# A change to a kernel

A Trainium2 kernel in raw Bass. Each change is traced through the code before it is run; then its result is given, and at the end why.

## The inputs

From the reference program:

~~~python
kernel_name = 'mk_macaron_d1_jaxref_r8_6e2d94'
~~~

The reference program's inputs, by name, type and shape:

~~~text
L0_attn_x: float32 [1, 2048, 128]
L0_attn_norm1_w: float32 [128]
L0_attn_norm1_b: float32 [128]
L0_attn_norm2_w: float32 [128]
L0_attn_norm2_b: float32 [128]
L0_attn_wq: float32 [128, 128]
L0_attn_wk: float32 [128, 128]
L0_attn_wv: float32 [128, 128]
L0_attn_wo: float32 [128, 128]
L0_attn_w1: float32 [512, 128]
L0_attn_b1: float32 [512]
L0_attn_w2: float32 [128, 512]
L0_attn_b2: float32 [128]
L0_attn_ls1: float32 [128]
L0_attn_ls2: float32 [128]
L0_ffn_Wr: float32 [128, 8]
L0_ffn_Wu: float32 [7, 128, 512]
L0_ffn_Wg: float32 [7, 128, 512]
L0_ffn_Wd: float32 [7, 512, 128]
L0_ffn_Wu_s: float32 [128, 512]
L0_ffn_Wg_s: float32 [128, 512]
L0_ffn_Wd_s: float32 [512, 128]
~~~

## The kernel

This version passes the check below. Parts that the changes do not touch are left out, as marked.

~~~python
import numpy as np
import concourse.bass as bass
from concourse import mybir
from contextlib import ExitStack
fp32 = mybir.dt.float32
bf16 = mybir.dt.bfloat16
u32 = mybir.dt.uint32
i32 = mybir.dt.int32
ALU = mybir.AluOpType
ACT = mybir.ActivationFunctionType
AX = mybir.AxisListType
P = 128
D = 128
SEQ = 2048
NT = SEQ // P
CH = 4
NCH = NT // CH
HID = 512
HC = HID // P
NE = 8
NX = NE - 1
NS = (SEQ + NX * (P - 1)) // P
PAST = NS * P
EPS = 1e-5
HEADS = 16
HD = D // HEADS
WINDOW = 125
NEG = -1e30
class Chain:
    def __init__(self, eng, sem):
        self.eng, self.sem, self.n = eng, sem, 0
    def mark(self, ins):
        self.n += 1
        ins.then_inc(self.sem, 1)
        return self.n
    def link(self, ins):
        self.eng.wait_ge(self.sem, self.mark(ins))
class Consts:
    IDENT = 0
    BEFORE = IDENT + P
    IOTA8 = BEFORE + P
    KTILE = IOTA8 + NE
    ITILE = KTILE + NT
    HALF = ITILE + NS * (NX - 1)
    WIDTH = HALF + NT
# ... lines 46 to 65 left out
class SharedExpert:
    def __init__(self, nc, ctx, tag, W, hT, x_sb, lo, hi, pU, pG, pY, sg):
        def sem(name):
            return ctx.enter_context(nc.semaphore(f"{tag}_shared_{name}"))
        self.W, self.hT, self.x_sb, self.pU, self.pG, self.pY, self.sg = W, hT, x_sb, pU, pG, pY, sg
        self.lo, self.n, self.steps = lo, hi - lo, (hi - lo) * HC
        self.bufs = min(2, hi - lo)
        self.aT = ctx.enter_context(nc.sbuf_tensor(f"{tag}_shared_aT", [P, self.bufs * HC, 512], fp32))
        self.up_done = sem("up_done")
        self.silu_done = sem("silu_done")
        self.a_ready = sem("a_ready")
        self.down_done = sem("down_done")
        self.added = sem("added")
    def rows(self, c):
        return slice(512 * (self.lo + c), 512 * (self.lo + c) + 512)
    def pe_up(self, pe, k):
        c, j = divmod(k, HC)
        if k >= 2:
            pe.wait_ge(self.a_ready, k - 1)
        pe.matmul(self.pG[k % 2], self.W.Wgs[:, P * j:P * j + P], self.hT[:, self.rows(c)], start=True, stop=True)
        pe.matmul(self.pU[k % 2], self.W.Wus[:, P * j:P * j + P], self.hT[:, self.rows(c)], start=True,
                  stop=True).then_inc(self.up_done, 1)
    def pe_down(self, pe, c):
        pe.wait_ge(self.a_ready, HC * c + HC)
        if c >= 1:
            pe.wait_ge(self.added, c)
        b = HC * (c % self.bufs)
        for t in range(CH):
            for j in range(HC):
                last = pe.matmul(self.pY[:, P * t:P * t + P], self.aT[:, b + j, P * t:P * t + P], self.W.Wds[:, j, :],
                                 start=j == 0, stop=j == HC - 1)
        last.then_inc(self.down_done, 1)
    def act_silu(self, act, k):
        act.wait_ge(self.up_done, k + 1)
        if k >= 2:
            act.wait_ge(self.a_ready, k - 1)
        act.activation(self.sg[:, k % 2, :], self.pG[k % 2], ACT.Silu).then_inc(self.silu_done, 1)
    def dve_mult(self, dve, k):
        c, j = divmod(k, HC)
        dve.wait_ge(self.silu_done, k + 1)
        if c >= self.bufs:
            dve.wait_ge(self.down_done, c - self.bufs + 1)
        dve.tensor_tensor(self.aT[:, HC * (c % self.bufs) + j, :], self.pU[k % 2], self.sg[:, k % 2, :], ALU.mult
                          ).then_inc(self.a_ready, 1)
    def dve_add(self, dve, c):
        dve.wait_ge(self.down_done, c + 1)
        x = self.x_sb[:, CH * (self.lo + c):CH * (self.lo + c) + CH, :]
        dve.scalar_tensor_tensor(x, self.pY.rearrange("p (t d) -> p t d", d=D), 0.5, x, ALU.mult, ALU.add
                                 ).then_inc(self.added, 1)
FRONT = 2
FRONT_STEPS = HC * FRONT + 2
BACK = NCH - 1
GATHERED_AHEAD = 1
def gather_results(pool, C, z, gathered, g):
    for t in range(CH * g, CH * g + CH):
        pool.indirect_dma_start(z[:, t, :], None, C.ys_dram,
                                bass.IndirectOffsetOnAxis(C.get_at[:, t:t + 1], 0)).then_inc(gathered[g], 16)
def moe(nc, C, W, x_sb, z, tag, x_in, x_out):
    first = x_in is not None
    NORM_FROM = 0 if first else NCH - 1
    ctx = ExitStack()
    with ctx:
        def sb(name, shape, dt=fp32):
            return ctx.enter_context(nc.sbuf_tensor(f"{tag}_{name}", shape, dt))
        def sem(name):
            return ctx.enter_context(nc.semaphore(f"{tag}_{name}"))
        bank = [ctx.enter_context(nc.psum_tensor(f"{tag}_bank{k}", [P, 512], fp32)) for k in range(8)]
# ... lines 133 to 162 left out
        ys = sb("ys", [P, 4, D])
        shared = SharedExpert(nc, ctx, tag, W, hT, x_sb, 0, BACK if first else NCH, [b[:, :] for b in pU], [b[:, :] for b in pG],
                              pY[0][:, :], sg)
        s_x = [sem(f"x_loaded{g}") for g in range(NCH)]
        s_v = sem("dve_chain")
        s_vareps = sem("var_ready")
# ... lines 169 to 199 left out
        def _(sp):
            if first:
                for g in range(NCH):
                    sp.dma_start(x_sb[:, CH * g:CH * g + CH, :],
                                 x_in.rearrange("(t p) d -> p t d", p=P)[:, CH * g:CH * g + CH, :]
# ... lines 205 to 210 left out
            for i in range(NS):
                sp.wait_ge(e_y, i + 1)
                sp.dma_start(ys_rows[:, i, :], ys[:, i % 4, :]).then_inc(s_ys[i % 4], 16)
            if not first:
                out_rows = x_out.rearrange("(t p) d -> p t d", p=P)
                for g in range(NCH):
                    sp.wait_ge(combined, CH * (g + 1))
                    sp.dma_start(out_rows[:, CH * g:CH * g + CH, :], x_sb[:, CH * g:CH * g + CH, :]
                                 ).then_inc(s_out, 16)
                sp.wait_ge(s_out, 16 * NCH)
        @block.gpsimd
        def _(pool):
            pool.wait_ge(C.s_const, 16)
            for g in range(NORM_FROM, NCH):
                pool.wait_ge(s_vareps, g - NORM_FROM + 1)
                pool.tensor_tensor(rstd[:, CH * g:CH * g + CH], mv[:, CH * g:CH * g + CH, 1],
                                   C.c[:, Consts.HALF:Consts.HALF + CH], ALU.pow).then_inc(s_rstd, 1)
            if first:
                pool.wait_ge(C.s_zeroed, 16 * 2)
            pool.wait_ge(s_put_at, 1)
            for t in range(NT):
                pool.indirect_dma_start(C.hs_dram, bass.IndirectOffsetOnAxis(put_at[:, t:t + 1], 0),
                                        h[:, t, :], None).then_inc(s_scat, 16)
            for k in range(4):
                pool.wait_ge(s_ys[k], 16 * len(range(k, NS, 4)))
            for g in range(GATHERED_AHEAD if first else NCH):
                gather_results(pool, C, z, gathered, g)
        @block.scalar
        def _(act):
            if first:
                C.load_consts(act)
            def evac_hT(n):
                g = NORM_FROM + n
                act.wait_ge(s_tr, n + 1)
                act.activation(hT[:, 512 * g:512 * g + 512], [pX, pAT][g % 2][:, :], ACT.Copy).then_inc(s_hT, 1)
            if first:
                evac_hT(0)
                evac_hT(1)
                shared.act_silu(act, 0)
                evac_hT(2)
                shared.act_silu(act, 1)
                evac_hT(3)
            else:
                shared.act_silu(act, 0)
                evac_hT(0)
                shared.act_silu(act, 1)
            act.wait_ge(s_ex_in, 1)
            act.activation(ex[:, :, :], lg[:, :, :], ACT.Exp).then_inc(s_ex, 1)
            for k in range(2, FRONT_STEPS):
                shared.act_silu(act, k)
            def evac_xsT(i):
                act.wait_ge(e_tr, i + 1)
                act.activation(xsT[:, i % 2, :], pX[:, 0:P], ACT.Copy).then_inc(e_xsT, 1)
            def store_y(i):
                act.wait_ge(e_dn, i + 1)
                if i >= 4:
                    act.wait_ge(s_ys[i % 4], 16 * (i // 4))
                act.activation(ys[:, i % 4, :], pY[i % 2][:, 0:P], ACT.Copy).then_inc(e_y, 1)
            evac_xsT(0)
            evac_xsT(1)
            for i in range(NS):
                act.wait_ge(e_up, i + 1)
                if i >= 2:
                    act.wait_ge(e_a, i - 1)
                else:
                    act.wait_ge(shared.a_ready, FRONT_STEPS)
                act.activation(sg[:, i % 2, :], pG[i % 2][:, :], ACT.Silu).then_inc(e_silu, 1)
                if i >= 2:
                    store_y(i - 2)
                if i + 2 < NS:
                    evac_xsT(i + 2)
            store_y(NS - 2)
            store_y(NS - 1)
            act.wait_ge(e_a, NS)
            for k in range(FRONT_STEPS, shared.steps):
                shared.act_silu(act, k)
        @block.vector
        def _(dve):
            ch = Chain(dve, s_v)
            if first:
                C.make_consts(nc, dve)
            dve.memset(ones8[:, :], 1.0)
            dve.memset(onehot[:, NT, :], 0.0)
            def statistics(g):
                if first:
                    dve.wait_ge(s_x[g], 16)
                for t in range(CH * g, CH * g + CH):
                    last = dve.bn_stats(stats[:, t, :], x_sb[:, t, :])
                ch.link(last)
                for t in range(CH * g, CH * g + CH):
                    last = dve.bn_aggr(mv[:, t, :], stats[:, t, :])
                ch.link(last)
                dve.tensor_scalar(mv[:, CH * g:CH * g + CH, 1], mv[:, CH * g:CH * g + CH, 1], EPS, None,
                                  ALU.add).then_inc(s_vareps, 1)
            def normalize(g):
                dve.wait_ge(s_rstd, g - NORM_FROM + 1)
                for t in range(CH * g, CH * g + CH):
                    dve.tensor_scalar(h[:, t, :], x_sb[:, t, :], mv[:, t, 0:1], rstd[:, t:t + 1],
                                      ALU.subtract, ALU.mult).then_inc(s_h, 1)
            statistics(NORM_FROM)
            for g in range(NORM_FROM, NCH):
                if g + 1 < NCH:
                    statistics(g + 1)
                normalize(g)
            plog = pR[:, 0:NT * NE].rearrange("p (t e) -> p t e", e=NE)
            dve.wait_ge(s_lg, 1)
            ch.link(dve.tensor_reduce(top[:, :], plog, AX.X, ALU.max))
            dve.tensor_tensor(lg[:, :, :], plog, top[:, :].unsqueeze(2).to_broadcast([P, NT, NE]),
                              ALU.subtract).then_inc(s_ex_in, 1)
            dve.wait_ge(s_ex_in, 1)
            ch.link(dve.tensor_scalar(cnt[:, :, :].rearrange("p e t -> p (e t)"),
                                      lg[:, :, :].rearrange("p t e -> p (t e)"), 0.0, -float(NE),
                                      ALU.is_ge, ALU.mult))
            cand = cnt[:, :, :].rearrange("p e t -> p (e t)").rearrange("p (t e) -> p t e", e=NE)
            iota = C.c[:, Consts.IOTA8:Consts.IOTA8 + NE].unsqueeze(1).to_broadcast([P, NT, NE])
            ch.link(dve.tensor_tensor(cand, cand, iota, ALU.add))
            ch.link(dve.tensor_reduce(top[:, :], cand, AX.X, ALU.min))
            ch.link(dve.tensor_scalar(top[:, :], top[:, :], float(NE), None, ALU.add))
            dve.tensor_tensor(onehot[:, 0:NT, :], iota, top[:, :].unsqueeze(2).to_broadcast([P, NT, NE]),
                              ALU.is_equal).then_inc(s_oh, 1)
            dve.wait_ge(s_ex, 1)
            ch.link(dve.tensor_reduce(prob[:, :], ex[:, :, :], AX.X, ALU.add))
            ch.link(dve.reciprocal(prob[:, :], prob[:, :]))
            shared.dve_mult(dve, 0)
            shared.dve_mult(dve, 1)
            ranks = pR[:, 256:256 + (NT + 1) * NE].rearrange("p (t e) -> p t e", e=NE)
            dve.wait_ge(s_rank, 1)
            ch.link(dve.tensor_copy(tiles[:, :], ranks[:, NT, :]))
            ch.link(dve.tensor_tensor(cnt[:, :, :], tiles[:, :].unsqueeze(2).to_broadcast([P, NE, NT]),
                                      C.c[:, Consts.KTILE:Consts.KTILE + NT].unsqueeze(1).to_broadcast([P, NE, NT]),
                                      ALU.is_gt))
            ch.link(dve.tensor_reduce(tiles[:, :], cnt[:, :, :], AX.X, ALU.add))
            ch.link(dve.tensor_tensor_scan(ends[:, :], ones8[:, :], tiles[:, :], 0.0, ALU.mult, ALU.add))
            ch.link(dve.tensor_tensor(base[:, :], ends[:, :], tiles[:, :], ALU.subtract))
            ch.link(dve.tensor_scalar(base[:, :], base[:, :], float(P), None, ALU.mult))
            ch.link(dve.memset(base[:, NX:NE], float(PAST)))
            ch.link(dve.tensor_tensor(ex[:, :, :], ranks[:, 0:NT, :],
                                      base[:, :].unsqueeze(1).to_broadcast([P, NT, NE]), ALU.add))
            ch.link(dve.tensor_tensor(ex[:, :, :], ex[:, :, :], onehot[:, 0:NT, :], ALU.mult))
            ch.link(dve.tensor_reduce(slot[:, :], ex[:, :, :], AX.X, ALU.add))
            dve.tensor_copy(put_at[:, :], slot[:, :]).then_inc(s_put_at, 1)
            ch.link(dve.tensor_scalar(get_at[:, :], slot[:, :], float(PAST), None, ALU.min))
            ch.link(dve.tensor_tensor(past[:, :, :],
                                      C.c[0:1, Consts.ITILE:Consts.HALF].rearrange("p (i e) -> p i e", e=NX - 1),
                                      ends[0:1, 0:NX - 1].unsqueeze(1).to_broadcast([1, NS, NX - 1]), ALU.is_ge))
            ch.link(dve.tensor_reduce(eidf[:, :], past[:, :, :], AX.X, ALU.add))
            dve.tensor_copy(eid[:, :], eidf[:, :]).then_inc(s_eid, 1)
            for k in range(2, FRONT_STEPS):
                shared.dve_mult(dve, k)
                if k % HC == 2 and k > HC:
                    shared.dve_add(dve, k // HC - 1)
            shared.dve_add(dve, FRONT - 1)
            def evac_eT(i):
                dve.wait_ge(e_at, i + 1)
                dve.tensor_copy(eT[:, i % 2, :, :], pAT[:, :].rearrange("p (c r) -> p c r", r=P)).then_inc(e_eT, 1)
            for i in range(NS):
                if i >= 2:
                    evac_eT(i - 2)
                dve.wait_ge(e_silu, i + 1)
                dve.tensor_tensor(a[:, i % 2, :], pU[i % 2][:, :], sg[:, i % 2, :], ALU.mult).then_inc(e_a, 1)
            evac_eT(NS - 2)
            evac_eT(NS - 1)
            def combine(g):
                dve.wait_ge(gathered[g], 16 * CH)
                dve.wait_ge(shared.added, g + 1)
                for t in range(CH * g, CH * g + CH):
                    dve.scalar_tensor_tensor(x_sb[:, t, :], z[:, t, :], prob[:, t:t + 1], x_sb[:, t, :],
                                             ALU.mult, ALU.add).then_inc(combined, 1)
            for k in range(FRONT_STEPS, shared.steps):
                shared.dve_mult(dve, k)
                if not first and k == HC * NCH - 1:
                    combine(0)
                if k % HC == 2 and k > HC * (FRONT + 1):
                    shared.dve_add(dve, k // HC - 1)
            if not first:
                combine(1)
                combine(2)
            shared.dve_add(dve, shared.n - 1)
            if not first:
                combine(3)
        @block.tensor
        def _(pe):
            ident = C.c[:, Consts.IDENT:Consts.IDENT + P]
            if first:
                pe.wait_ge(C.s_const, 16)
                pe.wait_ge(C.s_bits, 3)
            def turn(n):
                g = NORM_FROM + n
                pe.wait_ge(s_h, CH * n + CH)
                if n >= 2:
                    pe.wait_ge(s_hT, n - 1)
                for j in range(CH):
                    last = pe.transpose([pX, pAT][g % 2][:, P * j:P * j + P], h[:, CH * g + j, :], ident)
                last.then_inc(s_tr, 1)
            def logits(g):
                if g >= NORM_FROM:
                    pe.wait_ge(s_hT, g - NORM_FROM + 1)
                for t in range(CH * g, CH * g + CH):
                    last = pe.matmul(pR[:, NE * t:NE * t + NE], hT[:, P * t:P * t + P], W.Wr[:, :],
                                     start=True, stop=True)
                if g == NCH - 1:
                    last.then_inc(s_lg, 1)
            if first:
                turn(0)
                turn(1)
                pe.wait_ge(C.s_w[0], 16)
                logits(0)
                pe.wait_ge(C.s_w[1], 16 * 3)
                shared.pe_up(pe, 0)
                turn(2)
                logits(1)
                shared.pe_up(pe, 1)
                turn(3)
                logits(2)
            else:
                shared.pe_up(pe, 0)
                for g in range(NCH - 1):
                    logits(g)
                turn(0)
                shared.pe_up(pe, 1)
            logits(NCH - 1)
            def rank():
                pe.wait_ge(s_oh, 1)
                R = pR[:, 256:256 + (NT + 1) * NE]
                pe.matmul(R, C.before[:, :], onehot[:, :, :].rearrange("p t e -> p (t e)"), start=True, stop=False)
                for s in range(NT):
                    last = pe.matmul(R[:, NE * (s + 1):].rearrange("p (t e) -> p t e", e=NE), C.ones[:, :],
                                     onehot[:, s, :].unsqueeze(1).to_broadcast([P, NT - s, NE]),
                                     start=False, stop=s == NT - 1)
                last.then_inc(s_rank, 1)
            rank()
            for k in range(2, FRONT_STEPS):
                shared.pe_up(pe, k)
                if k % HC == 1:
                    shared.pe_down(pe, k // HC - 1)
            def expert_transpose(i):
                for k, (lo, hi) in enumerate(load_parts):
                    if i == lo:
                        pe.wait_ge(s_xs[k], 16)
                if i >= 1:
                    pe.wait_ge(e_xsT, i)
                pe.transpose(pX[:, 0:P], xs[:, i, :], ident).then_inc(e_tr, 1)
            expert = []
            def load_experts():
                regs = [pe.alloc_register(f"{tag}_expert{i}") for i in range(NS)]
                pe.load(regs, eid[0:1, 0:NS])
                expert.extend(pe.snap(x, donate=True, min_val=0, max_val=NX - 1) for x in regs)
            def expert_up(i):
                e = expert[i]
                pe.wait_ge(e_xsT, i + 1)
                if i >= 2:
                    pe.wait_ge(e_a, i - 1)
                else:
                    pe.wait_ge(shared.a_ready, FRONT_STEPS - 1 + i)
                pe.matmul(pG[i % 2][:, :], xsT[:, i % 2, :], W.Wg[:, bass.ds(e * HID, HID)], start=True, stop=True)
                pe.matmul(pU[i % 2][:, :], xsT[:, i % 2, :], W.Wu[:, bass.ds(e * HID, HID)], start=True,
                          stop=True).then_inc(e_up, 1)
            def expert_aT(i):
                pe.wait_ge(e_a, i + 1)
                if i >= 1:
                    pe.wait_ge(e_eT, i)
                for c in range(HC):
                    last = pe.transpose(pAT[:, P * c:P * c + P], a[:, i % 2, P * c:P * c + P], ident)
                last.then_inc(e_at, 1)
            def expert_down(i):
                e = expert[i]
                pe.wait_ge(e_eT, i + 1)
                if i >= 2:
                    pe.wait_ge(e_y, i - 1)
                for c in range(HC):
                    last = pe.matmul(pY[i % 2][:, 0:P], eT[:, i % 2, c, :], W.Wd[:, bass.ds(e * HID + c * P, P)],
                                     start=c == 0, stop=c == HC - 1)
                last.then_inc(e_dn, 1)
            pe.wait_ge(s_eid, 1)
            load_experts()
            pe.wait_ge(shared.added, FRONT)
            if first:
                pe.wait_ge(C.s_w[2], 16 * 3)
            expert_transpose(0)
            expert_transpose(1)
# ... lines 491 to 499 left out
            expert_down(NS - 1)
            for k in range(FRONT_STEPS, shared.steps):
                shared.pe_up(pe, k)
                if k % HC == 1:
                    pe.wait_ge(e_y, NS)
# ... lines 505 to 523 left out
SH = 2
SPT = HEADS // SH
NK = NT * SPT
LAG = 16
VALUES_AFTER = 2
MAX_AT, V_AT = 10.5, 16.0
OUT_AT = (-1, 2, 3)
NORM2_AT = (5.0, 7.0, 9.5)
NORM_AT = (-14, -10, -7)
TURN_AT = (0, 0.2, 2.5, 2.5)
PROJ_AT = ((6, 7, 14, 15), (1.5, 2.5, 7, 8), (6, 7, 14, 15), (6, 7, 14, 15))
SPLIT_AT = ((9.2, 17.2, 0), (4.7, 10.2, 0), (9.2, 17.2, 0), (9.2, 17.2, 0))
MROW = HD * 6
Q_PARTS = (0, 0, 1, 1, 0, 2)
K_PARTS = (0, 1, 0, 1, 2, 0)
def attention_timeline():
# ... lines 540 to 544 left out
    for t in range(NT):
# ... lines 546 to 551 left out
        for s in range(3):
            ev.append((done + OUT_AT[s], 3, ("out", t, s)))
        if t % CH == CH - 1 and t < NT - 1:
            c = t // CH
            for s in range(2):
                ev.append((done + NORM2_AT[s], 3, ("norm", c, 3 + s)))
            ev.append((done + NORM2_AT[2], 3, ("turn2", c)))
    for c in range(NCH):
        base = SPT * CH * (c - 1)
        for s in range(3):
            ev.append((base + (NORM_AT[s] if c else s - 3), 3, ("norm", c, s)))
        ev.append((base + TURN_AT[c], 3, ("turn", c)))
        for s, at in enumerate(PROJ_AT[c]):
            ev.append((base + at, 3, ("proj", c, s)))
        for which in range(2):
# ... lines 567 to 570 left out
            free = base + LAG + 1 + SPT * which
            ev.append((max(ready, free) if c else base + 27 - 0.1 * which, 3, ("stack", c, which)))
    ev.sort(key=lambda e: e[:2])
    return [e[2] for e in ev]
def attention(nc, A, C, W, x_sb, z):
    ctx = ExitStack()
    with ctx:
        def sb(name, shape, dt=fp32):
            return ctx.enter_context(nc.sbuf_tensor(f"att_{name}", shape, dt))
        def sem(name):
            return ctx.enter_context(nc.semaphore(f"att_{name}"))
        pS = [ctx.enter_context(nc.psum_tensor(f"att_scores{k}", [P, SH, 2 * P], fp32)) for k in range(3)]
        pT = [ctx.enter_context(nc.psum_tensor(f"att_turned{k}", [P, SH, 2, P], fp32)) for k in range(3)]
        pO = ctx.enter_context(nc.psum_tensor("att_out", [P, 512], fp32))
        pM = ctx.enter_context(nc.psum_tensor("att_jobs", [P, 512], fp32))
        def flat_bank(p):
            return p[:, :, :].rearrange("p i k -> p (i k)") if len(p.shape) == 3 else \
                p[:, :, :, :].rearrange("p i s k -> p (i s k)")
        sg = sb("shared_sg", [P, 2, HID])
        shared = SharedExpert(nc, ctx, "att", W, C.hT, x_sb, BACK, NCH, [flat_bank(pS[0]), flat_bank(pS[1])],
                              [flat_bank(pT[0]), flat_bank(pT[1])], flat_bank(pS[2]), sg)
        proj_bank = {("proj", 0, 1): flat_bank(pT[2]), ("proj", 0, 2): pO[:, :]}
# ... lines 593 to 638 left out
        splits = {e: n for n, e in enumerate(e for e in timeline if e[0] == "split")}
        first = timeline.index(("scores", 0))
        early, main = timeline[:first], timeline[first:]
        STACKED = 16 * len(Q_PARTS)
        def split_part(eng, ch, c, which, i):
# ... lines 644 to 658 left out
        def walk(events, does):
            for e in events:
                if e[0] in does:
                    does[e[0]](*e[1:])
        block = ctx.enter_context(nc.Block())
        @block.sync
        def _(sp):
            def load_rotary(c):
                for k, name in enumerate(("cos_table", "sin_table")):
                    sp.dma_start(rot[:, c % 2, k, :], A[name][:, 512 * c:512 * c + 512]).then_inc(s_rot[c % 2], 16)
            stack_fill = A["stack_fill"].bitcast(bf16)
            def fill(k):
                zero = stack_fill[0:1, :].rearrange("a (h n) -> a h n", n=512)
                ones = stack_fill[1:2, :].rearrange("a (h n) -> a h n", n=512)
                rest = P - MROW - 3
                sp.dma_start(qs[MROW:P, k, :, :], zero.to_broadcast([P - MROW, HEADS, 512])).then_inc(s_fill[k], 16)
                sp.dma_start(ks[MROW:MROW + 3, :, k, :], ones.to_broadcast([3, HEADS, 512])).then_inc(s_fill[k], 16)
                sp.dma_start(ks[MROW + 3:P, :, k, :], zero.to_broadcast([rest, HEADS, 512])).then_inc(s_fill[k], 16)
            def stack(c, which):
                sp.wait_ge(s_split[which], c + 1)
                if c >= 2 and which == 0:
                    sp.wait_ge(s_T, SPT * CH * (c - 1))
                    zero = stack_fill[0:1, :].rearrange("a (h n) -> a h n", n=512)
                    sp.dma_start(qs[MROW:MROW + 3, c % 2, :, :], zero.to_broadcast([3, HEADS, 512])
                                 ).then_inc(s_fill[c % 2], 16)
                if c >= 2 and which == 1:
                    sp.wait_ge(s_T, SPT * (CH * (c - 1) + 1))
                to = qs[:, c % 2, :, :] if which == 0 else ks[:, :, c % 2, :]
                for m, k in enumerate((Q_PARTS, K_PARTS)[which]):
                    sp.dma_start(to[HD * m:HD * m + HD, :, :], split[which][:, k, :]).then_inc(s_stack[which], 16)
                if which == (c > 0) and c + 2 < NCH:
                    load_rotary(c + 2)
            def max_rows(t):
                c, j = divmod(t, CH)
                sp.wait_ge(s_free, job[("max_turn", t)] + 1)
                for k in range(3):
                    sp.dma_start(qs[MROW + k:MROW + k + 1, c % 2, :, P * j:P * j + P],
                                 mrows[HEADS * k:HEADS * k + HEADS, t % 2, :]).then_inc(s_mr[t % 2], 16)
# ... lines 697 to 705 left out
            def norm(c, s):
                if s in (2, 4):
                    return
                norms[0] += 1
                pool.wait_ge(s_var, norms[0])
                pool.tensor_tensor(rstd[:, CH * c:CH * c + CH], mv[:, CH * c:CH * c + CH, 1],
                                   C.c[:, Consts.HALF:Consts.HALF + CH], ALU.pow).then_inc(s_rstd, 1)
            def do_split(c, which, i):
                if (c, which) != (0, 1):
                    split_part(pool, ch, c, which, i)
            def max_split(t):
                pool.wait_ge(s_max, HEADS * (t + 1))
                m, (p1, p2, p3) = mx[:, t % 4, :], (mparts[:, t % 2, HEADS * k:HEADS * k + HEADS] for k in range(3))
                ch.link(pool.tensor_copy(p1, m))
                ch.link(pool.tensor_tensor(mrest[:, :], m, p1, ALU.subtract))
                ch.link(pool.tensor_copy(p2, mrest[:, :]))
                pool.tensor_tensor(p3, mrest[:, :], p2, ALU.subtract).then_inc(s_ms, 1)
# ... lines 723 to 730 left out
        def _(act):
            def turn(c):
                act.wait_ge(s_full, job[("turn", c)] + 1)
                act.activation(hT[:, 512 * c:512 * c + 512], pM[:, :], ACT.Identity,
                               scale=W.n1w[:, 0:1], bias=W.n1b[:, 0:1]).then_inc(s_free, 1)
            def v(t):
                act.wait_ge(s_full, job[("v", t)] + 1)
                if t >= 3:
                    act.wait_ge(s_PV, SPT * (t - 1))
                act.activation(va[:, t % 3, :, 0:HD], pM[:, 0:P].rearrange("p (h d) -> p h d", d=HD),
                               ACT.Copy).then_inc(s_free, 1)
            def max_turn(t):
                act.wait_ge(s_full, job[("max_turn", t)] + 1)
                if t >= 2:
                    act.wait_ge(s_mr[t % 2], 48 * (t // 2))
                act.activation(mrows[:, t % 2, :], pM[:, 0:P // 2].bitcast(bf16)[0:3 * HEADS, :], ACT.Copy
                               ).then_inc(s_free, 1)
            def out(t, s):
                if s == 0:
                    act.wait_ge(s_PV, SPT * (t + 1))
                    if t >= 1:
                        act.wait_ge(s_full, job[("out", t - 1, 0)] + 1)
                    act.activation(oT[:, :, :], pO[:, :].rearrange("p (s q) -> p s q", q=P), ACT.Copy
                                   ).then_inc(s_oe, 1)
                if s == 1:
                    act.wait_ge(s_full, job[("out", t, 1)] + 1)
                    act.activation(oo[:, :], pM[:, 0:P], ACT.Copy).then_inc(s_free, 1)
            def turned(k):
                act.wait_ge(s_T, k + 1)
                if k >= 4:
                    act.wait_ge(s_PV, k - 3)
                if k < SPT:
                    src, dst = pT[k % 3][:, :, 1, :], pt[:, k % 4, :, 1, :]
                else:
                    src, dst = pT[k % 3][:, :, :, :], pt[:, k % 4, :, :, :]
                act.activation(dst, src, ACT.Exp).then_inc(s_exp, 1)
            def turn2(c):
                act.wait_ge(s_full, job[("turn2", c)] + 1)
                act.activation(hT[:, 512 * c:512 * c + 512], pM[:, :], ACT.Identity,
                               scale=W.n2w[:, 0:1], bias=W.n2b[:, 0:1]).then_inc(s_free, 1)
            for k in range(HC):
                shared.act_silu(act, k)
            walk(early, {"turn": turn})
            act.wait_ge(s_va, 1)
# ... lines 775 to 777 left out
        def _(dve):
            ch = Chain(dve, s_v)
            norms = [0]
            def norm(c, s):
# ... lines 782 to 790 left out
                if s in (1, 2, 4):
                    dve.wait_ge(s_rstd, norms[0])
                    for t in range(lo, hi):
                        src, dst = (x_sb[:, t, :], z[:, t, :]) if s == 1 else (z[:, t, :], h[:, t, :])
                        last = dve.tensor_scalar(dst, src, mv[:, t, 0:1], rstd[:, t:t + 1],
                                                 ALU.subtract, ALU.mult)
# ... lines 797 to 800 left out
                if s == 3:
                    dve.wait_ge(s_free, job[("out", c * CH + CH - 1, 2)] + 1)
                src = x_sb if s == 0 else z
                for t in range(lo, hi):
                    last = dve.bn_stats(stats[:, t, :], src[:, t, :])
# ... lines 806 to 811 left out
            def proj(c, s):
                dve.wait_ge(s_full, job[("proj", c, s)] + 1)
                dve.wait_ge(s_rot[c % 2], 32 * (c // 2 + 1))
                if c >= 1:
                    dve.wait_ge(s_split[s // 2], c)
                src = proj_bank.get(("proj", c, s), pM[:, :])
                dve.scalar_tensor_tensor(part[:, s // 2, s % 2, :], src, HD ** -0.5 if s < 2 else 1.0,
                                         rot[:, c % 2, s % 2, :], ALU.mult, ALU.mult).then_inc(s_rope, 1)
                dve.wait_ge(s_rope, 4 * c + s + 1)
                dve.sem_inc(s_free, 1)
# ... lines 822 to 834 left out
            def scores(k):
                t = k // SPT
                dve.wait_ge(s_S, k + 1)
                for i in range(SH):
                    n = SH * k + i
                    head = n % HEADS
                    if n >= 4:
                        dve.wait_ge(s_max, n - 3)
                    if t >= 4 and head == 0:
                        dve.wait_ge(s_ms, t - 3)
                    keys = slice(0, 2 * P) if t else slice(P, 2 * P)
                    dve.tensor_tensor_reduce(junk[:, n % 4, keys], pS[k % 3][:, i, keys],
                                             C.masks32[:, keys], 1.0, -3e38, ALU.add, ALU.max,
                                             mx[:, t % 4, head:head + 1]).then_inc(s_max, 1)
            def do_split(c, which, i):
                if (c, which) == (0, 1):
                    split_part(dve, ch, c, which, i)
# ... lines 852 to 854 left out
            ch.link(dve.tensor_tensor(W.woT[:, :], W.woT[:, :], W.ls1[:, :], ALU.mult))
            shared.dve_mult(dve, 0)
            shared.dve_mult(dve, 1)
            norm(0, 0)
            shared.dve_mult(dve, 2)
            norm(0, 1)
            shared.dve_mult(dve, 3)
            norm(0, 2)
            rest = early[early.index(("norm", 0, 2)) + 1:]
# ... lines 864 to 870 left out
        def _(pe):
            ident = C.c[:, Consts.IDENT:Consts.IDENT + P]
            nth_norm = {}
            for e in timeline:
                if e[0] == "norm" and e[2] in (2, 4):
                    nth_norm[e[1], e[2]] = len(nth_norm) + 1
            def start(e):
                if e in proj_bank:
                    return
                if e == ("proj", 0, 3):
                    pe.wait_ge(s_free, job[("proj", 0, 0)] + 1)
                elif job[e] >= 1:
                    pe.wait_ge(s_free, job[e])
            def turn(c):
                start(("turn", c))
                pe.wait_ge(s_h, nth_norm[c, 2])
                for j in range(CH):
                    last = pe.transpose(pM[:, P * j:P * j + P], h[:, CH * c + j, :], ident)
                last.then_inc(s_full, 1)
            def turn2(c):
                start(("turn2", c))
                pe.wait_ge(s_h, nth_norm[c, 4])
                for j in range(CH):
                    last = pe.transpose(pM[:, P * j:P * j + P], h[:, CH * c + j, :], ident)
                last.then_inc(s_full, 1)
            def proj(c, s):
                start(("proj", c, s))
                pe.matmul(proj_bank.get(("proj", c, s), pM[:, :]), (W.wqT, W.wqrT, W.wkT, W.wkrT)[s][:, :], hT[:, 512 * c:512 * c + 512],
                          start=True, stop=True).then_inc(s_full, 1)
            def v(t):
                start(("v", t))
                pe.matmul(pM[:, 0:P], hT[:, P * t:P * t + P], W.wvT[:, :], start=True, stop=True
                          ).then_inc(s_full, 1)
            def max_turn(t):
                start(("max_turn", t))
                pe.wait_ge(s_ms, t + 1)
                pe.transpose(pM[:, 0:P // 2].bitcast(bf16)[0:3 * HEADS, :], mparts[:, t % 2, :], C.identb[:, :]
                             ).then_inc(s_full, 1)
            def out(t, s):
                start(("out", t, s))
                if s == 0:
                    pe.wait_ge(s_oe, t + 1)
                    for j in range(HEADS // 4):
                        last = pe.transpose(pM[:, P * j:P * j + P], oT[:, j, :], ident)
                    last.then_inc(s_full, 1)
                if s == 1:
                    pe.transpose(pM[:, 0:P], o[:, :], ident).then_inc(s_full, 1)
                if s == 2:
                    pe.matmul(pM[:, 0:P], oo[:, :], W.woT[:, :], start=True, stop=True).then_inc(s_full, 1)
            def key_tile(t):
                return slice(P * (t % (2 * CH)), P * (t % (2 * CH)) + P)
            def scores(k):
# ... lines 923 to 930 left out
                for i in range(SH):
# ... lines 932 to 935 left out
                    if t % (2 * CH):
                        last = pe.matmul(dst, q, keys[:, key_tile(t - 1).start:key_tile(t).stop], start=True, stop=True)
                    else:
                        if t:
                            pe.matmul(dst[:, 0:P], q, keys[:, key_tile(t - 1)], start=True, stop=True)
                        last = pe.matmul(dst[:, P:], q, keys[:, key_tile(t)], start=True, stop=True)
                last.then_inc(s_S, 1)
            def turned(k):
# ... lines 944 to 947 left out
                if k >= 3:
                    pe.wait_ge(s_exp, k - 2)
                sides = (0, 1) if t else (1,)
                dst = pT[k % 3]
                mask = C.masksT[:, :].rearrange("p (s q) -> p s q", q=P)[:, sides[0]:, :]
                pe.matmul(dst[:, :, sides[0]:, :], C.identb[:, :],
                          mask.unsqueeze(1).to_broadcast([P, SH, len(sides), P]), start=True, stop=False)
                for i in range(SH):
                    head = (SH * k + i) % HEADS
                    keys = ks[:, head, :, :].rearrange("p c n -> p (c n)")
                    for s in sides:
                        last = pe.matmul(dst[:, i, s, :], keys[:, key_tile(t - 1 + s)],
                                         qs[:, c % 2, head, P * j:P * j + P], start=False,
                                         stop=i == SH - 1 and s == 1)
                last.then_inc(s_T, 1)
            def values(k):
                t = k // SPT
                if k == 0:
                    pe.wait_ge(s_free, job[("v", 0)] + 1)
                if k % SPT == 0 and t >= 1:
                    pe.wait_ge(s_free, job[("v", t)] + 1)
                    pe.wait_ge(s_oe, t)
# ... lines 970 to 980 left out
            for k in range(HC):
                shared.pe_up(pe, k)
            pe.wait_ge(C.s_w2, 16 * C.N_W2)
            projected = early.index(("proj", 0, 3)) + 1
# ... lines 985 to 989 left out
def ffn(nc, C, W, x_sb, z):
    ctx = ExitStack()
    with ctx:
        def sb(name, shape, dt=fp32):
            return ctx.enter_context(nc.sbuf_tensor(f"ffn_{name}", shape, dt))
        def sem(name):
            return ctx.enter_context(nc.semaphore(f"ffn_{name}"))
        bank = [ctx.enter_context(nc.psum_tensor(f"ffn_bank{k}", [P, 512], fp32)) for k in range(8)]
# ... lines 998 to 1009 left out
        s_hT = sem("hT_ready")
        s_w = sem("w2_scaled")
        s_xz = sem("residual_ready")
        s_up = sem("up_done")
# ... lines 1014 to 1016 left out
        NK = NCH * HC
        norms = [NCH - 1] + list(range(NCH - 1))
        block = ctx.enter_context(nc.Block())
        @block.gpsimd
        def _(pool):
            ch = Chain(pool, s_p)
            def pow(n):
                lo = CH * norms[n]
                pool.wait_ge(s_var, n + 1)
                pool.tensor_tensor(rstd[:, lo:lo + CH], mv[:, lo:lo + CH, 1],
                                   C.c[:, Consts.HALF:Consts.HALF + CH], ALU.pow).then_inc(s_rstd, 1)
            def residual(g):
                xg = x_sb[:, CH * g:CH * g + CH, :]
                ch.link(pool.tensor_tensor(xg, xg, z[:, CH * g:CH * g + CH, :], ALU.add))
                pool.tensor_tensor(xg, xg, W.b2[:, :].unsqueeze(1).to_broadcast([P, CH, D]), ALU.add).then_inc(s_xz, 1)
# ... lines 1032 to 1041 left out
        def _(dve):
            ch = Chain(dve, s_v)
            def norm(n, src):
                layer_norm(dve, ch, src, stats, mv, h, s_var, s_rstd, rstd, CH * norms[n], CH * norms[n] + CH, n, s_h)
            norm(0, z)
            dve.tensor_tensor(W.w2T[:, :, :], W.w2T[:, :, :], W.ls2[:, :].unsqueeze(1).to_broadcast([P, HC, D]),
                              ALU.mult).then_inc(s_w, 1)
            for g in range(NCH):
                dve.wait_ge(s_dn, g + 1)
                dve.wait_ge(s_xz, g + 1)
                xg = x_sb[:, CH * g:CH * g + CH, :]
                dve.tensor_tensor(xg, pY[g % 2][:, :].rearrange("p (t d) -> p t d", d=D), xg, ALU.add).then_inc(s_add, 1)
                if g < NCH - 1:
                    dve.wait_ge(s_add, g + 1)
                    norm(g + 1, x_sb)
        @block.scalar
        def _(act):
            def turned(n):
                g = norms[n]
                act.wait_ge(s_tr, n + 1)
                if n == 0:
                    act.activation(hT[:, 512 * g:512 * g + 512], pT[n % 2][:, :], ACT.Identity,
                                   scale=W.n2w[:, 0:1], bias=W.n2b[:, 0:1]).then_inc(s_hT, 1)
                else:
                    act.activation(hT[:, 512 * g:512 * g + 512], pT[n % 2][:, :], ACT.Copy).then_inc(s_hT, 1)
            for k in range(NK):
# ... lines 1068 to 1072 left out
                if k == HC + 1:
                    turned(0)
                if g >= 2 and c == HC - 1:
                    turned(g - 1)
            turned(NCH - 1)
        @block.tensor
        def _(pe):
            ident = C.c[:, Consts.IDENT:Consts.IDENT + P]
            def turn(n):
                pe.wait_ge(s_h, CH * n + CH)
                if n >= 2:
                    pe.wait_ge(s_hT, n - 1)
                for j in range(CH):
                    last = pe.transpose(pT[n % 2][:, P * j:P * j + P], h[:, CH * norms[n] + j, :], ident)
                last.then_inc(s_tr, 1)
            def down(g):
                pe.wait_ge(s_g, HC * g + HC)
                if g == 0:
                    pe.wait_ge(s_w, 1)
                if g >= 2:
                    pe.wait_ge(s_add, g - 1)
                for j in range(CH):
                    for c in range(HC):
                        last = pe.matmul(pY[g % 2][:, P * j:P * j + P], fT[:, g % 2, c, P * j:P * j + P],
                                         W.w2T[:, c, :], start=c == 0, stop=c == HC - 1)
                last.then_inc(s_dn, 1)
            for g in range(NCH):
                if g == NCH - 1:
                    pe.wait_ge(s_hT, 1)
                for c in range(HC):
                    if g >= 1:
                        pe.wait_ge(s_g, HC * (g - 1) + c + 1)
                    pe.matmul(pF[c][:, :], W.w1T[:, P * c:P * c + P], hT[:, 512 * g:512 * g + 512],
                              start=True, stop=True).then_inc(s_up, 1)
                    if g == 1 and c == 1:
                        turn(0)
                if g >= 2:
# ... lines 1110 to 1114 left out
def store(nc, x_sb, x_out):
    with nc.semaphore("stored") as s_out, nc.Block() as block:
        @block.sync
        def _(sp):
            sp.dma_start(x_out.rearrange("(t p) d -> p t d", p=P), x_sb[:, :, :]).then_inc(s_out, 16)
            sp.wait_ge(s_out, 16)
class Shared:
    pass
def program(nc, A, out, upto="x3"):
    ctx = ExitStack()
    with ctx:
        def sb(name, shape, dt=fp32):
            return ctx.enter_context(nc.sbuf_tensor(name, shape, dt))
        def sem(name):
            return ctx.enter_context(nc.semaphore(name))
        C, W = Shared(), Shared()
        C.hs_dram = nc.dram_tensor("sorted_rows", [PAST + SEQ, D], fp32).ap()
        C.ys_dram = nc.dram_tensor("sorted_results", [PAST + P, D], fp32).ap()
        C.c = sb("consts", [P, Consts.WIDTH])
        C.before = sb("before", [P, P], bf16)
        C.ones = sb("ones", [P, P], bf16)
        C.s_const = sem("consts_loaded")
        C.s_w = [sem(f"{k}_weights_loaded") for k in ("router", "shared", "expert")]
        C.s_zero = sem("zeros_written")
        C.s_zeroed = sem("scratch_zeroed")
        C.s_bits = sem("bf16_consts_ready")
        x_sb = sb("x_rows", [P, NT, D])
        C.h = sb("h_rows", [P, NT, D])
        C.gathered = {tag: [sem(f"{tag}_gathered{g}") for g in range(NCH)] for tag in ("m1", "m2")}
        C.hT = sb("moe_hT", [P, SEQ])
        C.prob = sb("prob", [P, NT])
        C.get_at = sb("get_at", [P, NT], u32)
# ... lines 1147 to 1153 left out
        def load_consts(eng):
            eng.dma_start(C.c[:, :], A["const_table"]).then_inc(C.s_const, 16)
            eng.dma_start(C.masks32[:, :], A["mask_table"]).then_inc(C.s_mask, 16)
        def load_moe_weights(eng):
# ... lines 1158 to 1166 left out
            ):
                eng.dma_start(dst, src).then_inc(C.s_w[kind], 16)
            eng.wait_ge(C.s_zero, 1)
            for dst, n in ((C.hs_dram[0:PAST, :], NS), (C.ys_dram[PAST:PAST + P, :], 1)):
# ... lines 1171 to 1173 left out
            def row(name):
                return A[name].rearrange("(a n) -> a n", a=1).to_broadcast([P, D])
            def column(name):
                return A[name].rearrange("(p a) -> p a", a=1)
# ... lines 1178 to 1187 left out
        def make_consts(nc, dve):
            dve.memset(C.zeros[:, :, :], 0.0).then_inc(C.s_zero, 1)
            dve.wait_ge(C.s_const, 16)
            dve.tensor_copy(C.before[:, :], C.c[:, Consts.BEFORE:Consts.BEFORE + P]).then_inc(C.s_bits, 1)
            dve.memset(C.ones[:, :], 1.0).then_inc(C.s_bits, 1)
            dve.tensor_copy(C.identb[:, :], C.c[:, Consts.IDENT:Consts.IDENT + P])
            dve.wait_ge(C.s_mask, 16)
            dve.tensor_copy(C.masksT[:, :], C.masks32[:, 2 * P:4 * P]).then_inc(C.s_bits, 1)
        C.zeros = sb("zeros", [P, 1, D])
        C.s_mask = sem("masks_loaded")
        C.s_w2 = sem("block_weights_loaded")
        C.masks32 = sb("masks32", [P, 4 * P])
        C.masksT = sb("masksT", [P, 2 * P], bf16)
        C.identb = sb("identb", [P, P], bf16)
# ... lines 1202 to 1208 left out
        C.N_W2 = 16
        z = sb("z_rows", [P, NT, D])
        C.load_consts, C.load_moe_weights, C.load_block_weights, C.make_consts = (
            load_consts, load_moe_weights, load_block_weights, make_consts)
# ... lines 1213 to 1221 left out
_INS = ["L0_attn_x", "L0_attn_norm1_w", "L0_attn_norm1_b", "L0_attn_norm2_w", "L0_attn_norm2_b",
# ... lines 1223 to 1238 left out
def kernel(**inputs):
    import concourse.bacc as bacc
    from concourse.bass_utils import run_bass_kernel_spmd
    nc = bacc.Bacc("TRN2", target_bir_lowering=False, num_devices=1)
    arrays = inputs_for_launch(inputs)
    args = {n: nc.dram_tensor(n, a.shape, mybir.dt.from_np(a.dtype), kind="ExternalInput").ap()
            for n, a in arrays.items()}
    out = nc.dram_tensor("out", (1, SEQ, D), fp32, kind="ExternalOutput").ap()
    program(nc, args, out)
    r = run_bass_kernel_spmd(nc, [arrays], core_ids=[0])
    return r.results[0]["out"]
~~~

## The check

Each version is built for the chip and then run in the instruction-level simulator with its race detector on. The run must end, and the outputs must be finite and agree with the reference within bounds. A version can fail by a data race, a semaphore race, a deadlock, NaN or inf, wrong values, a read of memory that it has not written, or a refusal by the build. The simulator fills memory that was never written with NaN and refuses most reads of bytes that still belong to an earlier tile. The race detector takes semaphore waits and drains, with what follows from them, as order. Queue order serves between TensorE's matmuls and transposes, except in the row-tile case below; on another engine it does not order a compute instruction's write after an earlier compute instruction's read, whatever the distance. It also counts as data races, when nothing orders them, two engines on one PSUM bank and 32-partition quadrant, reads included; two matmuls from different row tiles of one tiling mode into one bank and quadrant; and two Pool instructions in which different Q7 cores both read or both write the same 16 partitions, the cores being counted from each operand's start partition. A wait on an engine's compute instruction covers its earlier compute instructions. Most reads of SBUF or PSUM bytes last written under another tensor's name are refused, padding included.

## Change 1, to the kernel above

~~~diff
--- before.py
+++ after.py
@@ -243,20 +243,11 @@
                 g = NORM_FROM + n
                 act.wait_ge(s_tr, n + 1)
                 act.activation(hT[:, 512 * g:512 * g + 512], [pX, pAT][g % 2][:, :], ACT.Copy).then_inc(s_hT, 1)
-            if first:
-                evac_hT(0)
-                evac_hT(1)
-                shared.act_silu(act, 0)
-                evac_hT(2)
-                shared.act_silu(act, 1)
-                evac_hT(3)
-            else:
-                shared.act_silu(act, 0)
-                evac_hT(0)
-                shared.act_silu(act, 1)
+            for n in range(NCH - NORM_FROM):
+                evac_hT(n)
             act.wait_ge(s_ex_in, 1)
             act.activation(ex[:, :, :], lg[:, :, :], ACT.Exp).then_inc(s_ex, 1)
-            for k in range(2, FRONT_STEPS):
+            for k in range(FRONT_STEPS):
                 shared.act_silu(act, k)
             def evac_xsT(i):
                 act.wait_ge(e_tr, i + 1)
@@ -332,7 +323,6 @@
             ch.link(dve.tensor_reduce(prob[:, :], ex[:, :, :], AX.X, ALU.add))
             ch.link(dve.reciprocal(prob[:, :], prob[:, :]))
             shared.dve_mult(dve, 0)
-            shared.dve_mult(dve, 1)
             ranks = pR[:, 256:256 + (NT + 1) * NE].rearrange("p (t e) -> p t e", e=NE)
             dve.wait_ge(s_rank, 1)
             ch.link(dve.tensor_copy(tiles[:, :], ranks[:, NT, :]))
@@ -355,7 +345,7 @@
                                       ends[0:1, 0:NX - 1].unsqueeze(1).to_broadcast([1, NS, NX - 1]), ALU.is_ge))
             ch.link(dve.tensor_reduce(eidf[:, :], past[:, :, :], AX.X, ALU.add))
             dve.tensor_copy(eid[:, :], eidf[:, :]).then_inc(s_eid, 1)
-            for k in range(2, FRONT_STEPS):
+            for k in range(1, FRONT_STEPS):
                 shared.dve_mult(dve, k)
                 if k % HC == 2 and k > HC:
                     shared.dve_add(dve, k // HC - 1)
@@ -415,20 +405,18 @@
                 turn(1)
                 pe.wait_ge(C.s_w[0], 16)
                 logits(0)
-                pe.wait_ge(C.s_w[1], 16 * 3)
-                shared.pe_up(pe, 0)
                 turn(2)
                 logits(1)
-                shared.pe_up(pe, 1)
                 turn(3)
-                logits(2)
             else:
-                shared.pe_up(pe, 0)
-                for g in range(NCH - 1):
-                    logits(g)
+                logits(0)
+                logits(1)
                 turn(0)
-                shared.pe_up(pe, 1)
-            logits(NCH - 1)
+            logits(2)
+            logits(3)
+            if first:
+                pe.wait_ge(C.s_w[1], 16 * 3)
+            shared.pe_up(pe, 0)
             def rank():
                 pe.wait_ge(s_oh, 1)
                 R = pR[:, 256:256 + (NT + 1) * NE]
@@ -439,7 +427,7 @@
                                      start=False, stop=s == NT - 1)
                 last.then_inc(s_rank, 1)
             rank()
-            for k in range(2, FRONT_STEPS):
+            for k in range(1, FRONT_STEPS):
                 shared.pe_up(pe, k)
                 if k % HC == 1:
                     shared.pe_down(pe, k // HC - 1)
~~~

### Trace

1. The hunks in order:
 - ScalarE (`act`): `evac_hT(n)` runs for every n before the Exp. `act_silu` 0 and 1 move behind it, into `range(FRONT_STEPS)`. Touches `hT`, `sg`, `s_hT`, `silu_done`.
 - VectorE: `dve_mult(dve, 1)` is removed from before the `s_rank` wait.
 - VectorE: its loop becomes `range(1, FRONT_STEPS)`. Touches `aT`, `a_ready`, `x_sb`, `added`.
 - TensorE: `pe_up` 0 and 1 leave the turn/logits sequence. `pe_up(0)` comes after `logits(3)`, and the `C.s_w[1]` wait moves with it.
 - TensorE: the loop after `rank()` becomes `range(1, FRONT_STEPS)`. Touches `pG`, `pU`, `pY[0]`, `aT`, `up_done`, `down_done`.

2. ScalarE order, first moe. NORM_FROM = 0, so `evac_hT` 0..3 run and wait for `s_tr` 1..4. TensorE issues turn(0), turn(1), logits(0), turn(2), logits(1), turn(3). turn(2) waits for `s_hT >= 1` and turn(3) for `s_hT >= 2`; evac 0 and 1 need only turns 0 and 1. Next comes `act.wait_ge(s_ex_in, 1)`, which VectorE raises after `s_lg`, and `logits(3)` raises `s_lg` with no silu needed. No cycle there.

3. ScalarE order, second moe. NORM_FROM = 3, so there is one `evac_hT(0)` on g = 3. TensorE does logits(0), logits(1), turn(0), logits(2), logits(3). Only logits(3) has g >= NORM_FROM, and it waits for `s_hT >= 1`. turn(0) precedes it. Closed.

4. Does the later first silu hang against `rank()`? `dve_mult(0)` waits for `silu_done >= 1`. `act_silu(0)` waits for `up_done >= 1`, and `pe_up(0)` is issued before `rank()`. `rank` waits for `s_oh`, which VectorE raised before its `s_ex` wait. VectorE then waits for `s_rank`, which needs no `a_ready`. The chain drains.

5. Slot counts for k = 0, 1, 2 and 9. `pe_up(1)` has no `a_ready` wait, since k < 2. `pe_up(2)` waits for `a_ready >= 1`, from `dve_mult(0)`. `pe_up(9)` waits for `a_ready >= 8`. `act_silu(2)` waits for `a_ready >= 1` before rewriting `sg[:, 0]`. VectorE still issues mults 0..9 exactly once, so `a_ready` ends at 10 = FRONT_STEPS as before. Closed by `a_ready, k - 1`.

6. Weight wait: `C.s_w[1] >= 48` still precedes `pe_up(0)` when `first`. In the second moe TensorE has already used these weights. Closed.

7. VectorE loop at k = 1. The condition is `if k % HC == 2 and k > HC`, with HC = 512/128 = 4. 1 % 4 = 1, so no add. At k = 2 there is none either, since 2 > 4 is false. At k = 6 comes `dve_add(0)`; k = 9 has none. The add after the loop is `dve_add(FRONT - 1)` = `dve_add(1)`. The VectorE side is unaltered in adds.

8. TensorE loop at k = 1. The lines are
 `shared.pe_up(pe, k)`
 `if k % HC == 1:`
 `shared.pe_down(pe, k // HC - 1)`.
 There is no `k > HC` guard. Before, k began at 2, so the condition first held at k = 5, giving c = 0, and then at k = 9, giving c = 1. Now 1 % 4 = 1 holds and c = 1 // 4 - 1 = -1. An extra `pe_down(pe, -1)` is issued.

9. What does c = -1 do? `pe.wait_ge(self.a_ready, HC * c + HC)` is a wait for -4 + 4 = 0, met at once. `if c >= 1` is false. `b = HC * (c % self.bufs)`: `bufs = min(2, hi - lo)`, with hi - lo = BACK = 3 in the first moe, so bufs = 2. In Python -1 % 2 = 1, so b = 4. The indices are therefore in range, and the build has no address reason to refuse. The 16 matmuls read `self.aT[:, 4 + j, P*t:P*t+P]` for j = 0..3 and t = 0..3, and write `pY[:, 0:512]`.

10. Who writes `aT[:, 4..7, :]` before that read? The only printed writer is `dve_mult`, at index `HC * (c % self.bufs) + j`. k = 0..3 fill 0..3; k = 4..7 fill 4..7. `dve_mult(4)` needs `silu_done >= 5`, then `up_done >= 5`, from `pe_up(4)`, which TensorE issues after `pe_down(-1)`. So on every schedule the stationary operand is read while all of slots 4..7 is unwritten. `aT` is allocated by the constructor as "m1"-style `{tag}_shared_aT`, with no memset in it. The read is of never-written SBUF, or of bytes that another tensor's name wrote if the address was reused; both are refused kinds.

11. Would the bad value survive to the output? `pe_down(0)` at k = 5 writes all of `pY` with `start=j == 0`, which clears the `has_written` bits over the bank and overwrites, as the Trainium skill's PSUM page states. The garbage itself might be replaced, yet the unwritten read has already happened.

12. Further effect: `last.then_inc(self.down_done, 1)` also fires for c = -1, so `down_done` is one too high. `dve_add(0)` waits for `down_done >= 1`, already met. Yet it comes after `dve_mult(6)`, which needs `pe_up(6)`, issued after `pe_down(0)`; it is still ordered. `dve_add(1)` waits for `down_done >= 2`, met by c = -1 and c = 0. The instruction before it, `dve_mult(9)`, needs only `pe_up(9)`, while `pe_down(1)` follows that. VectorE can therefore read `pY` while TensorE writes it: a second fault, a bank race, reached later in the run.

13. Does the early `pY[0]` write also disturb another tenant of the bank? Nine roles (pX, pAT, pR, two each of pU, pG, pY) fit in eight banks, so one is shared. The assignment is in left-out lines, so nothing is claimed from it.

14. Weighing. The first fault met is the extra `pe_down(-1)` in the first moe, right after `pe_up(1)`: certain on every schedule, with `a_ready >= 0` no barrier at all. It reads `aT` slots 4..7, which have no earlier writer. The `down_done` offset and its race on `pY` come at k = 9, later. The unwritten read might instead be reported as NaN in the matmul, or the race might be the one reported; the read of unwritten memory is the most direct forecast.

Verdict before the run: it reads memory that it has not written, or goes out of bounds (chance of passing: 2 in 100).

### Result

The version read memory that it had not written, or went out of bounds.

~~~text
RuntimeError: Attempt to read data for sbuf tensor m1_shared_aT (id: 65) accessed memory that's uninitialized
~~~

## Trying a fix

Steps 8 to 10 found it: the message's `m1_shared_aT` is the first moe's `aT`, whose slots 4 to 7 the extra `pe_down(pe, -1)` at k = 1 reads. A `k > HC` guard removes that call and its surplus `down_done` count, and keeps `pe_up(1)` after `rank()`.

~~~diff
--- before.py
+++ after.py
@@ -430,5 +430,5 @@
             for k in range(1, FRONT_STEPS):
                 shared.pe_up(pe, k)
-                if k % HC == 1:
+                if k % HC == 1 and k > HC:
                     shared.pe_down(pe, k // HC - 1)
             def expert_transpose(i):
~~~

With the guard, downs are issued only at k = 5 and k = 9, for c = 0 and c = 1, after `a_ready` reaches 4 and 8. `down_done` is then exact again, so `dve_mult(8)` and `dve_add(1)` wait for the intended down. `pe_up` and `act_silu` still run once per k, and `hT` is complete before `pe_up(0)`. The remaining risk is an unprinted tenant of the shared bank; it looks small, since the moved steps only come later. Chance of passing: 94 in 100.

The patched version passed the check.

The pass confirms that the extra down at k = 1 was the fault and that nothing behind it fails the check; the patched version was not run on a chip. The guard cures it: the premature read and the surplus `down_done` count both go, and no wait is added. It gives up no part of the change. No run tested the change's moved `pe_up` and `act_silu` hunks one by one.

## Why change 1 failed

The deciding rule, refusal of unwritten reads, is the checker's; the index arithmetic is in the code. Before the change, `range(2, FRONT_STEPS)` protected the unguarded `if k % HC == 1` on TensorE, since it first held at k = 5.

A chip would likely be harmed as well (not run). The garbage in `pY` is overwritten by `pe_down(0)`, but with `down_done` one too high `dve_add(1)` can read `pY` during `pe_down(1)`. The Trainium skill's page on PSUM says such a collision raises an error and returns wrong data.

The trace in hindsight. Step 8 decided it, and steps 9 and 10 gave it its consequence; all three hold. The result settles the doubt in step 14 over whether NaN or the race would be reported instead: the uninitialized read came first. The second fault, of step 12, follows from the printed code but no run shows it; the patched version does not have it, because there `down_done` counts only c = 0 and c = 1 before `dve_add(1)`. Step 13 touched left-out bank assignments and rightly claimed nothing from them.

To carry over. When a loop's start is lowered, evaluate each modulo condition in its body at the newly included trips. A derived index of -1 can wrap to a legal slot, make its wait threshold 0 and add a surplus semaphore increment.
